# A change to a kernel

A Trainium2 kernel in raw Bass. Each change is traced through the code before it is run; then its result is given, and at the end why.

## The inputs

From the reference program:

~~~python
kernel_name = 'mk_adaln_ffn_d2_seqx_r4_b8ac17'
~~~

The reference program's inputs, by name, type and shape:

~~~text
x: float32 [32, 64, 512]
itok_B_1_198: int32 [32]
itok_B_0_7: int32 [32]
fside_8xS_0: float32 [8, 64]
L0_cond_weights: float32 [200, 64, 64]
L0_ffn_W_r: float32 [8, 512]
L0_ffn_b_r: float32 [8]
L0_ffn_W1: float32 [2048, 512]
L0_ffn_b1: float32 [2048]
L0_ffn_W2: float32 [512, 2048]
L0_ffn_b2: float32 [512]
L0_ffn_A1: float32 [8, 8, 512]
L0_ffn_B1: float32 [8, 2048, 8]
L0_ffn_A2: float32 [8, 8, 2048]
L0_ffn_B2: float32 [8, 512, 8]
L1_cond_weights: float32 [8, 64, 64]
L1_ffn_gate_w: float32 [512, 8]
L1_ffn_w_gate: float32 [8, 512, 352]
L1_ffn_w_up: float32 [8, 512, 352]
L1_ffn_w_down: float32 [8, 352, 512]
L1_ffn_sw_gate: float32 [512, 704]
L1_ffn_sw_up: float32 [512, 704]
L1_ffn_sw_down: float32 [704, 512]
~~~

## The kernel

This version passes the check below. Parts that the changes do not touch are left out, as marked.

~~~python
from contextlib import ExitStack
import concourse.bass as bass
from concourse import mybir
F32 = mybir.dt.float32
F32R = mybir.dt.float32r
BF16 = mybir.dt.bfloat16
I32 = mybir.dt.int32
ALU = mybir.AluOpType
ACT = mybir.ActivationFunctionType
AX = mybir.AxisListType
P = 128
D = 512
DC = D // P
SEQ = 64
E = 8
SUP = 512
TPS = SUP // P
LORA_SCALE = 2.0
def adaln_ffn(nc, x, itok0, itok1, side, cond0, router0, router0_b, w1b, b1, b2, b2s,
              cond1, gate1, wgu1, wdn1, sgu1, sdn1, out):
    N = x.shape[0]
    J = N // P
    NS = N // SUP
    FT = w1b.shape[0]
    ER = router0.shape[1] - E
    assert ER % E == 0
# ... lines 27 to 38 left out
    WT = (DC + 1) * P + ER
    WROW = w1b.shape[2]
    UR = ER + 2 * E
# ... lines 42 to 51 left out
    with ExitStack() as top:
        def sem(name):
            return top.enter_context(nc.semaphore(name))
        def tensors(stack):
            return lambda name, shape, dt=F32: stack.enter_context(nc.sbuf_tensor(name, shape, dt))
# ... lines 57 to 62 left out
        zero16 = sb("zero16", [P, SUP], BF16)
# ... lines 64 to 85 left out
        b2s_hi = sb("b2s_hi", [P, D], F32R)
        b2s_lo = sb("b2s_lo", [P, D], F32R)
        b2_rows = sb("b2_rows", [P, D])
        bias1 = sb("bias1", [P, FT])
        rb_rows = sb("rb_rows", [P, E])
# ... lines 91 to 102 left out
        ur_raw = sb("ur_raw", [P, DC, ER + E])
        ur_hi = sb("ur_hi", [P, DC, UR], F32R)
        u1_lo = sb("u1_lo", [P, DC, ER], F32R)
        early = ExitStack()
        b2s_raw = tensors(early)("b2s_raw", [P, D])
        early.close()
        lg_t = sb("lg_t", [2 * E, SUP])
        lg = sb("lg", [P, J, 2, E])
        rt = {"oh0": oh_base, **{n: sb(f"rt_{n}", [P, J, E]) for n in ("l", "p", "q", "oh1")}}
        rc = {n: sb(f"rc_{n}", [P, J]) for n in ("m", "s")}
# ... lines 113 to 116 left out
        h0 = [sb(f"h0{u}", [P, SUP]) for u in range(2)]
# ... lines 118 to 172 left out
        sh_u = sb("sh_u", [HALF, SUP])
        sh_g = sb("sh_g", [P, SUP])
        sh_hi = sb("sh_hi", [P, SH, SUP], F32R)
        sh_lo = sb("sh_lo", [P, FULL, SUP], F32R)
        lgt1 = sb("lgt1", [2 * E, SUP])
        shared.close()
        routed = ExitStack()
        sb = tensors(routed)
        eg_hi = sb("eg_hi", [P, 2, DC, 2 * H1], F32R)
        eg_lo = sb("eg_lo", [P, 2, DC, 2 * H1], F32R)
        xg = [sb(f"xg{u}", [P, D]) for u in range(2)]
        e_raw = sb("e_raw", [P, DC * 2 * H1 + HC * D])
        ed_hi = sb("ed_hi", [P, 2, HC, D], F32R)
        ed_lo = sb("ed_lo", [P, 2, HC, D], F32R)
        xg_hi = sb("xg_hi", [P, DC, P], F32R)
        xg_lo = sb("xg_lo", [P, DC, P], F32R)
        xg_f = sb("xg_f", [P, DC * P])
        rs = sb("rs", [P, H1])
        ru = sb("ru", [P, H1])
        rg = sb("rg", [P, HC * P])
        xg += [sb(f"xg{u}", [P, D]) for u in range(2, 4)]
        rgt_hi = sb("rgt_hi", [P, HC, P], F32R)
        rgt_lo = sb("rgt_lo", [P, HC, P], F32R)
        rgt_f = sb("rgt_f", [P, HC * P])
        yt = [sb(f"yt{u}", [P, D]) for u in range(4)]
        routed.close()
        l1.close()
        const_set = sem("const_set")
# ... lines 201 to 207 stand in the diff
        u1_done = sem("u1_done")
        u1_read = sem("u1_read")
        w01t_done = sem("w01t_done")
        mexp_ok = sem("mexp_ok")
        mt_done = sem("mt_done")
        mt_read = sem("mt_read")
        z_ok = sem("z_ok")
        warm = sem("warm")
        bd_zero = sem("bd_zero")
        split_small = sem("split_small")
        x_in_s = [sem(f"x_in_s{u}") for u in range(2)]
        cond_done = sem("cond_done")
        xt_hi_done = sem("xt_hi_done")
        xt_lo_done = sem("xt_lo_done")
        xt_st = [sem(f"xt_st{u}") for u in range(2)]
        rch = sem("rch")
        r_max = sem("r_max")
        r_exp = sem("r_exp")
        w01_ok = sem("w01_ok")
        wt_sb = sem("wt_sb")
        wrow_st = sem("wrow_st")
        w2_hi_done = sem("w2_hi_done")
        w2_lo_done = sem("w2_lo_done")
        w1_in = [sem(f"w1_in{u}") for u in range(2)]
        w1_hi_done = sem("w1_hi_done")
        w1_lo_done = sem("w1_lo_done")
        w1_st = [sem(f"w1_st{u}") for u in range(2)]
        w1s_in = [sem(f"w1s_in{u}") for u in range(2)]
# ... lines 236 to 341 left out
        def half_of(k):
            return slice(k * J // 2, (k + 1) * J // 2)
# ... lines 344 to 355 left out
        def load_block(eng, n, j, h, landed):
            at = (n * TPS + j) * 2 + h
            b = eng.value_load(it_row[0][0:1, at:at + 1], min_val=0, max_val=cond0.shape[0] // SEQ - 1)
            eng.dma_start(bd[h * SEQ:(h + 1) * SEQ, n * TPS + j, h * SEQ:(h + 1) * SEQ],
                          cond0[bass.ds(b * SEQ, SEQ), :]).then_inc(landed, 16)
# ... lines 361 to 370 left out
        def _(sp):
# ... lines 372 to 377 left out
            def load_bd(n):
                for j in range(TPS // 2 if n == 2 else TPS):
                    load_block(sp, n, j, 0, bd_in[n][0])
# ... lines 381 to 478 left out
            zero32 = zero16[:].bitcast(F32)
# ... lines 480 to 511 left out
            for s in range(NS - 2):
                store_acc(s)
            sp.wait_ge(slot_st, 16 * 2 * J)
            sp.dma_start(slot_tab[:], slot_d.rearrange("(t p) o -> t p o", p=P)).then_inc(slot_in, 16)
            for s in range(NS - 2, NS):
                store_acc(s)
            for e in range(1, E):
                load_expert(e)
            sp.wait_ge(out_st, 16 * NS)
            sp.wait_ge(zero_st, 16 * 4)
            sp.wait_ge(y_st, 16 * SLOT_TILES)
        @block.gpsimd
        def _(pool):
            pool.sem_inc(w1_lo_done, 2)
            nc.gpsimd.memset(ident[:], 0.0).then_inc(const_set, 1)
            nc.gpsimd.memset(ident16[:], 0.0).then_inc(const_set, 1)
            nc.gpsimd.iota(rev8[:], pattern=[[-1, E]], base=E, channel_multiplier=0,
                           allow_small_or_imprecise_dtypes=True).then_inc(const_set, 1)
            nc.gpsimd.memset(zero16[:], 0.0).then_inc(const_set, 1)
            nc.gpsimd.memset(ones16[:], 1.0).then_inc(const_set, 1)
            nc.gpsimd.iota(tok_id[:], pattern=[[P, J]], base=0, channel_multiplier=1).then_inc(const_set, 1)
            pool.wait_ge(const_set, 6)
            nc.gpsimd.affine_select(out=tri[:], in_=ones16[:], compare_op=ALU.is_gt, fill=0.0,
                                    base=0, pattern=[[1, P]], channel_multiplier=-1).then_inc(const_set, 1)
            nc.gpsimd.affine_select(out=ident[:], in_=ident[:], compare_op=ALU.not_equal, fill=1.0,
                                    base=0, pattern=[[-1, P]], channel_multiplier=1).then_inc(const_set, 1)
            nc.gpsimd.affine_select(out=ident16[:], in_=ident16[:], compare_op=ALU.not_equal, fill=1.0,
                                    base=0, pattern=[[-1, P]], channel_multiplier=1).then_inc(const_set, 1)
# ... lines 540 to 546 stand in the diff
                        load_block(pool, n, j, 0, bd_in[n][1])
            def low_w1(i, u):
                pool.wait_ge(w1_hi_done, i + 1)
                nc.gpsimd.tensor_tensor(w_hl[u][:, WT:WT + ER], w_raw[u][:, WT - ER:WT],
                                        w_hl[u][:, WT - ER:WT].bitcast(F32), ALU.subtract)
                nc.gpsimd.tensor_tensor(w_hl[u][:, WT + ER:2 * WT], w_raw[u][:, 0:WT - ER],
                                        w_hl[u][:, 0:WT - ER].bitcast(F32), ALU.subtract).then_inc(w1_lo_done, 1)
            for f in range(FT):
                low_w1(f, f % 2)
            with pool.Fori(0, J) as j:
                for h in range(2):
                    load_matrix(pool, cw1, 1, SEQ, cw1_in[h], j, h)
            pool.wait_ge(g_done, 2 + (NS - 1) * FT)
            def load_s(n):
                u = n % 2
                if n < DC:
                    for k in range(2):
                        pool.dma_start(s_raw[u][:, k * HP:(k + 1) * HP],
                                       sgu1[n * P:(n + 1) * P, k * HP:(k + 1) * HP]).then_inc(s_in[u], 16)
                else:
                    q = 2 * (n - DC)
                    pool.dma_start(s_raw[u][:, 0:D], sdn1[q * P:(q + 1) * P, :]).then_inc(s_in[u], 16)
                    if q + 1 < FULL:
                        pool.dma_start(s_raw[u][:, D:2 * D], sdn1[(q + 1) * P:(q + 2) * P, :]).then_inc(s_in[u], 16)
                    else:
                        for k in range(2):
                            pool.dma_start(s_raw[u][k * HALF:(k + 1) * HALF, D:2 * D], sdn1[FULL * P:HP, :])\
                                .then_inc(s_in[u], 16)
# ... lines 575 to 581 left out
            for n in range(2, DC + SH // 2):
                if n - 2 < DC and n % 2 == 0:
                    pool.wait_ge(sg_lo_done[0], n // 2)
                elif n - 2 < DC:
                    pool.wait_ge(s_hi_done, n - 1)
                    hi, lo, raw = shared_halves(n - 2)
                    nc.gpsimd.tensor_tensor(lo, raw, hi.bitcast(F32), ALU.subtract).then_inc(sg_lo_done[1], 1)
                    pool.wait_ge(sg_lo_done[1], n // 2)
                else:
                    pool.wait_ge(s_hi_done, n - 1)
                    hi, lo, raw = shared_halves(n - 2)
                    nc.gpsimd.tensor_tensor(lo, raw, hi.bitcast(F32), ALU.subtract).then_inc(sd_lo_done, 1)
                    pool.wait_ge(sd_lo_done, n - 1 - DC)
                load_s(n)
            for n in range(DC + SH // 2 - 2, DC + SH // 2):
                pool.wait_ge(s_hi_done, n + 1)
                hi, lo, raw = shared_halves(n)
                nc.gpsimd.tensor_tensor(lo, raw, hi.bitcast(F32), ALU.subtract).then_inc(sd_lo_done, 1)
# ... lines 600 to 621 left out
            def x_low(t):
                pool.wait_ge(xg_f_done, t + 1)
                nc.gpsimd.tensor_tensor(xg_lo[:].rearrange("p c n -> p (c n)"), xg_f[:],
                                        xg_hi[:].rearrange("p c n -> p (c n)").bitcast(F32), ALU.subtract)\
# ... lines 626 to 631 left out
            def g_low(t):
                pool.wait_ge(rgt_f_done, t + 1)
                nc.gpsimd.tensor_tensor(rgt_lo[:].rearrange("p c n -> p (c n)"), rgt_f[:],
                                        rgt_hi[:].rearrange("p c n -> p (c n)").bitcast(F32), ALU.subtract)\
                    .then_inc(rgt_lo_done, 1)
            pool.wait_ge(xc_st, 16 * NS)
            pool.wait_ge(zero_st, 16 * 4)
            pool.wait_ge(slot_ok, 1)
            pool.wait_ge(gu_done, NS * SH)
            gather(0)
            gather(1)
            nc.gpsimd.memset(rg[:, H1:HC * P], 0.0).then_inc(rg_zero, 1)
            x_low(0)
            products(0)
            x_low(1)
            pool.wait_ge(sy_done, NS * TPS)
            for t in range(2, 5):
                gather(t)
            for t in range(SLOT_TILES):
                g_low(t)
                if t + 1 < SLOT_TILES:
                    products(t + 1)
                if t + 2 < SLOT_TILES:
                    x_low(t + 2)
                if t + 5 < SLOT_TILES:
                    gather(t + 5)
                if t:
                    scatter_add(t - 1)
            scatter_add(SLOT_TILES - 1)
        @block.scalar
        def _(act):
            act.sem_inc(h1_done, 2)
# ... lines 664 to 671 stand in the diff
                             (b2_rows[:], b2[0:1, :].partition_broadcast(P))):
                act.dma_start(dst, src).then_inc(small_in, 16)
            def high_w2(f):
                act.wait_ge(w1_in[f % 2], 16 * (f // 2 + 1))
                if f == KEEP:
                    for u in range(2):
                        act.wait_ge(xt_st[u], 32)
                nc.scalar.copy(w2_hi[:, f, :], w_raw[f % 2][:, WT:WROW]).then_inc(w2_hi_done, 1)
            def high_w1(f):
                u = f % 2
                act.wait_ge(w1_in[u], 16 * (f // 2 + 1))
                if f >= 2:
                    act.wait_ge(w1_st[u], 16 * (f // 2))
                    act.wait_ge(d_done, f)
                    act.wait_ge(h1_done, f + 1)
                nc.scalar.copy(w_hl[u][:, 0:WT], w_raw[u][:, 0:WT]).then_inc(w1_hi_done, 1)
            def high_x(n):
                for c in range(DC):
                    act.wait_ge(cond_done, 1 + n * DC + c + 1)
                    nc.scalar.copy(xt_of(n)[0][:, c, :], ps_y[:, c, :]).then_inc(xt_hi_done, 1)
            def logits_and_u1(n):
                act.wait_ge(u1_done, n + 1)
                act.wait_ge(lgt_done, n)
                nc.scalar.copy(lg_t[:], ps_h[ER:UR, n % 2, :]).then_inc(lgt_cp, 1)
                nc.scalar.copy(u1t[0:ER, n * SUP:(n + 1) * SUP], ps_h[0:ER, n % 2, :])
                nc.scalar.copy(u1t[ER:P, n * SUP:(n + 1) * SUP], ps_h[0:ER, n % 2, :]).then_inc(u1_read, 1)
            def exps(k):
                js = half_of(k)
                act.wait_ge(r_max, k + 1)
                nc.scalar.activation(rt["q"][:, js], rt["l"][:, js], ACT.Exp).then_inc(r_exp, 1)
            def masks(s):
                for k, m in enumerate((m_base, m_step)):
                    act.wait_ge(mt_done, 2 * s + k + 1)
                    nc.scalar.copy(m[:, s * SUP:(s + 1) * SUP], mask_bank(s, k)).then_inc(mt_read, 1)
            def rho_rows(k):
                act.wait_ge(w01t_done, k + 1)
                nc.scalar.copy(rho_t[k][:], ps_u[0:J // 2, 1, 0:P]).then_inc(wt_sb, 1)
# ... lines 709 to 728 stand in the diff
                act.wait_ge(a_done, i + 1)
                act.wait_ge(g_done, i + 1)
                nc.scalar.activation(h0[u][:], ps_h[:, u, :], ACT.Gelu_apprx_tanh, bias=b).then_inc(h0_done, 1)
                if sums is not None:
                    move_sums(sums)
                act.wait_ge(z_done, i + 3)
                act.wait_ge(g1_done, i + 1)
                nc.scalar.activation(h1[u][:], ps_h[:, u, :], ACT.Gelu_apprx_tanh, bias=b).then_inc(h1_done, 1)
            for f in range(FT):
                gelus(f, f, f % 2)
                if f + 2 < FT:
# ... lines 740 to 745 stand in the diff
                    jj = s * TPS + j
                    act.wait_ge(y_done, 1 + jj + 1)
                    nc.scalar.activation(t[:], ps_y[:, j, :], ACT.Copy, scale=w01[:, 0, jj:jj + 1])\
                        .then_inc(y_moved, 1)
            for s in range(1, NS):
                for f in range(FT):
                    if s == 1 and f == 1:
                        rho_rows(1)
                    gelus(s * FT + f, f, f % 2, s - 1 if f == 1 else None)
                    if s + 1 < NS and f == 1:
                        masks(s + 1)
            through(act, l0_over, 5)
            def high_s(n):
                u = n % 2
                act.wait_ge(s_in[u], 32 * (n // 2 + 1) + (16 if n == DC + SH // 2 - 1 else 0))
                hi, lo, raw = shared_halves(n)
                nc.scalar.copy(hi, raw).then_inc(s_hi_done, 1)
            def rows_step(s, k):
                if k in (2, 3):
                    for c in (2 * k - 4, 2 * k - 3):
                        act.wait_ge(xt1_done, s * DC + c + 1)
                        if s >= 2:
                            act.wait_ge(gu_done, (s - 1) * SH)
                        nc.scalar.copy(xs_hi[s % 2][:, c, :], ps_u[:, c % 2, :]).then_inc(xs_hi_done, 1)
                if k == 4:
                    act.wait_ge(lg1_done, s + 1)
                    if s:
                        act.wait_ge(lgt1_done, s)
# ... lines 774 to 776 left out
            nc.scalar.activation(c1["m"][:], zero16[:, 0:J], ACT.Silu)
# ... lines 778 to 804 left out
            def x_high(t, first=False):
                act.wait_ge(xgt_done, t + 1)
                nc.scalar.copy(xg_hi[:].rearrange("p c n -> p (c n)"), ps_u[:, 0, :]).then_inc(xg_hi_done, 1)
                if not first:
                    act.wait_ge(xg_lo_done, t)
                nc.scalar.copy(xg_f[:], ps_u[:, 0, :]).then_inc(xg_f_done, 1)
            def silu(t, u, first=False):
                if not first:
# ... lines 813 to 818 left out
            def g_high(t, first=False):
                act.wait_ge(rgt_done, t + 1)
                nc.scalar.copy(rgt_hi[:].rearrange("p c n -> p (c n)"), ps_u[:, 1, 0:HC * P]).then_inc(rgt_hi_done, 1)
                if not first:
# ... lines 823 to 830 left out
            def copies(t, n, stored, nxt=True, nxt2=True):
                u = n % 2
                if nxt:
                    silu(t + 1, 1 - u)
                g_high(t, first=stored is None and n == 0)
                if nxt:
                    up(t + 1, 1 - u)
                if nxt2:
                    x_high(t + 2)
                weigh(t, n, stored)
            x_high(0, first=True)
            silu(0, 0, first=True)
            up(0, 0)
            x_high(1)
            act.wait_ge(sy_done, NS * TPS)
            for t in range(4):
                copies(t, t, None)
            with act.Fori(1, (SLOT_TILES - 2) // 4) as m:
                for n in range(4):
                    copies(m * 4 + n, n, (m * 4 + n - 3) * 16)
            for t in range((SLOT_TILES - 2) // 4 * 4, SLOT_TILES):
                copies(t, t % 4, (t - 3) * 16, t + 1 < SLOT_TILES, t + 2 < SLOT_TILES)
        @block.vector
        def _(dve):
            dve.sem_inc(xt_lo_done, 4)
            dve.sem_inc(g_done, 2)
            dve.sem_inc(g1_done, 2)
            nc.vector.memset(bd[:], 0.0).then_inc(bd_zero, 1)
# ... lines 859 to 876 stand in the diff
            def logits(n):
                dve.wait_ge(lgt_done, n + 1)
                link(nc.vector.tensor_copy(lg[:, n * TPS:(n + 1) * TPS].rearrange("p j k e -> p (j k e)"),
                                           ps_u[:, 0, lgt_at(n):lgt_at(n + 1)]))
                dve.sem_inc(lu_done, 1)
            count = [0]
            def link(ins):
                count[0] += 1
                ins.then_inc(rch, 1)
                dve.wait_ge(rch, count[0])
# ... lines 887 to 893 stand in the diff
                if bias is not None:
# ... lines 895 to 900 stand in the diff
                link(tt(p, q, over_e(s), ALU.mult))
            def choose(rt, rc, k, w, js=slice(0, J)):
                p, q, m, oh = (t[:, js] for t in (rt["p"], rt["q"], rc["m"], rt[f"oh{k}"]))
                width = js.stop - js.start
                link(nc.vector.tensor_reduce(w, p, AX.X, ALU.max))
                link(tt(q, p, over_e(w), ALU.is_equal))
                link(tt(q, q, rev8[:].unsqueeze(1).to_broadcast([P, width, E]), ALU.mult))
                link(nc.vector.tensor_reduce(m, q, AX.X, ALU.max))
                link(tt(oh, q, over_e(m), ALU.is_equal))
                if k == 0:
                    link(nc.vector.tensor_scalar(q, p, 1.0, None, ALU.add))
                    link(tt(q, q, oh, ALU.mult))
                    link(tt(p, p, q, ALU.subtract))
            def spread_masks(s, to):
                js = slice(s * TPS, (s + 1) * TPS)
                for k, oh in enumerate((oh_base, oh_step)):
# ... lines 917 to 927 stand in the diff
                link(tt(oh_step[:, js], rt["oh1"][:, js], oh_base[:, js], ALU.subtract))
            def place_z(n):
                s, k = n // 2, n % 2
                z, cols = (z_base, z_step)[k][:, s % 2, :], slice(s * SUP, (s + 1) * SUP)
                dve.wait_ge(mt_read, n + 1)
                dve.wait_ge(u1_read, s + 1)
                link(tt(zf[k][:], u1t[:, cols], (m_base, m_step)[k][:, cols], ALU.mult))
                link(nc.vector.tensor_copy(z, zf[k][:]))
                tt(z[ER:P], zf[k][ER:P, :], z[ER:P].bitcast(F32), ALU.subtract).then_inc(z_ok, 1)
            def low_w2(f):
                dve.wait_ge(w2_hi_done, f + 1)
# ... lines 939 to 956 stand in the diff
                n = i * G_OPS
                dve.wait_ge(h1_done, i + 3)
                tt(h1[u][:], h1[u][:], wb[:, v, :], ALU.mult).then_inc(gch, 1)
                dve.wait_ge(h0_done, i + 1)
                dve.wait_ge(gch, n + 1)
                tt(h0[u][:], h0[u][:], h1[u][:], ALU.add).then_inc(gch, 1)
                dve.wait_ge(d_done, i + 1)
                dve.wait_ge(gch, n + 2)
                nc.vector.tensor_copy(g_hi[u][:], h0[u][:]).then_inc(gch, 1)
                dve.wait_ge(gch, n + 3)
                tt(g_lo[u][:], h0[u][:], g_hi[u][:].bitcast(F32), ALU.subtract).then_inc(g_done, 1)
                if sums is not None:
                    add_sums(sums, range(TPS // 2, TPS))
                nc.vector.tensor_copy(g1_hi[u][:], h1[u][:]).then_inc(gch, 1)
                dve.wait_ge(gch, n + 4)
                tt(g1_lo[u][:], h1[u][:], g1_hi[u][:].bitcast(F32), ALU.subtract).then_inc(g1_done, 1)
            def bias_rows(s):
                dve.wait_ge(xres_in, (s + 1) * 16 * TPS)
                for j in range(TPS):
                    jj = s * TPS + j
                    last = nc.vector.scalar_tensor_tensor(out=xres[:, j, :], in0=b2_rows[:], scalar=wsum[:, jj:jj + 1],
                                                          in1=xres[:, j, :], op0=ALU.mult, op1=ALU.add)
                last.then_inc(xb_done, 1)
            def low_rank(s):
                dve.wait_ge(d_done, 2 + (s + 1) * FT)
                cols = slice(s * SUP, (s + 1) * SUP)
                tt(zz[:], ps_u[:, 0, :], m_base[:, cols], ALU.mult).then_inc(ech, 1)
# ... lines 984 to 990 left out
                tt(z2_lo[:], zz[:], z2_hi[:].bitcast(F32), ALU.subtract).then_inc(z2_ok, 1)
# ... lines 992 to 995 left out
            def add_sums(s, js):
                dve.wait_ge(xb_done, s + 1)
                for j in js:
# ... lines 999 to 1002 left out
            for s in range(NS):
                v = s % 2
                dve.wait_ge(wb_in[v], (s // 2 + 1) * 16)
                if s == 0:
                    for f in range(FT):
                        hidden_tile(f, v, f % 2)
                        if f + 2 < FT:
# ... lines 1010 to 1012 left out
                            low_w2(f + 2)
                        if f == 1:
                            route(1)
# ... lines 1016 to 1032 left out
            def diagonals(s):
                u = s % 2
                for h in range(2):
                    rows = slice(h * SEQ, (h + 1) * SEQ)
# ... lines 1037 to 1043 left out
            def low_s(n):
                dve.wait_ge(s_hi_done, n + 1)
                hi, lo, raw = shared_halves(n)
                tt(lo, raw, hi.bitcast(F32), ALU.subtract).then_inc(sg_lo_done[0], 1)
            def rows_step(s, k):
# ... lines 1049 to 1059 left out
                elif k < 4:
                    for c in (2 * k - 4, 2 * k - 3):
                        dve.wait_ge(xs_hi_done, s * DC + c + 1)
                        tt(xs_lo[s % 2][:, c, :], ps_u[:, c % 2, :], xs_hi[s % 2][:, c, :].bitcast(F32),
                           ALU.subtract).then_inc(xs_lo_done, 1)
# ... lines 1065 to 1068 left out
            def route_tokens(k):
                if k == 0:
                    dve.wait_ge(lg1_read, NS)
                    softmax(q1, c1, lg1[:], None, r1_max, r1_exp)
# ... lines 1073 to 1114 left out
            def place_tokens(ca, xa, xb_, tot):
                oh0, oh1 = q1["oh0"][:], q1["oh1"][:]
                link(tt(xb_[:], xa[:], ex["t"][:], ALU.subtract))
                link(nc.vector.tensor_scalar(xb_[:], xb_[:], float(P), None, ALU.mult))
                link(tt(ca[:], ca[:], tot, ALU.subtract))
# ... lines 1120 to 1127 left out
            def split_expert(e, u, k):
# ... lines 1129 to 1136 left out
                elif k == 1:
                    dve.wait_ge(e_ch, 2 * e + 1)
                    for c in range(DC):
                        tt(eg_lo[:, u, c], raw_g[:, c], eg_hi[:, u, c].bitcast(F32), ALU.subtract)
# ... lines 1141 to 1144 left out
                else:
                    dve.wait_ge(e_ch, 2 * e + 2)
                    for c in range(full):
                        tt(ed_lo[:, u, c], raw_d[:, c], ed_hi[:, u, c].bitcast(F32), ALU.subtract)
                    tt(ed_lo[0:tail, u, full], raw_t, ed_hi[0:tail, u, full].bitcast(F32), ALU.subtract)\
# ... lines 1150 to 1156 left out
            tt(gate_hl[:, :, 1, :], gate_raw[:], gate_hl[:, :, 0, :].bitcast(F32), ALU.subtract).then_inc(gate_done, 1)
# ... lines 1158 to 1163 left out
            for s in range(NS):
                for q in range(SH):
# ... lines 1166 to 1179 left out
                    if o < FULL:
                        tt(sh_lo[:, o, :], sh_g[:], sh_hi[:, o, :].bitcast(F32), ALU.subtract).then_inc(slo_done, 1)
                    else:
                        tt(sh_hi[HALF:P, o, :], sh_g[HALF:P, :], sh_hi[HALF:P, o, :].bitcast(F32), ALU.subtract)\
# ... lines 1184 to 1211 left out
                        for k in ((0, 1), (2,), (3,), ())[j]:
                            split_expert(0, 0, k)
            for e in range(1, E):
                dve.wait_ge(e_in, 48 * (e + 1))
                if e >= 2:
                    tiles = dve.value_load(last_tile[0:1, e:e + 1], min_val=0, max_val=SLOT_TILES)
                    dve.wait_ge(ry_done, 1 + tiles)
                for k in range(4):
                    split_expert(e, e % 2, k)
        @block.tensor
        def _(pe):
            mm = nc.tensor.matmul
            def logit_rows(n):
                pe.wait_ge(lgt_cp, n + 1)
                pe.wait_ge(lu_done, n)
                for j in range(TPS):
                    at = lgt_at(n, j)
                    last = nc.tensor.transpose(ps_u[:, 0, at:at + 2 * E], lg_t[:, j * P:(j + 1) * P],
                                               ident[0:2 * E, 0:2 * E])
                last.then_inc(lgt_done, 1)
            def keep_warm(bank, count):
                for _ in range(count):
                    mm(bank, zero16[:, 0:P], zero16[:], start=True, stop=True)
            pe.sem_inc(z_done, 2)
            pe.sem_inc(d_done, 2)
            opened(pe, cond_done, y_done, ry_done)
            pe.wait_ge(const_set, 9)
            keep_warm(ps_h[:, 0, :], 30)
# ... lines 1240 to 1248 stand in the diff
                        logit_rows(between)
                    pe.wait_ge(xt_lo_done, n * DC + c + 1)
                    for j in range(TPS):
                        last = mm(ps_y[:, c, j * P:(j + 1) * P], x_in[u][:, j, c * P:(c + 1) * P],
                                  bd[:, n * TPS + j, :], start=True, stop=True)
                    last.then_inc(cond_done, 1)
            def router_and_u1(n):
                o, (hi, lo) = ps_h[:, n % 2, :], xt_of(n)
                pe.wait_ge(xt_lo_done, 4 + (n + 1) * DC)
                if n == 0:
                    pe.wait_ge(split_small, 5)
                if n >= 2:
                    pe.wait_ge(lgt_cp, n - 1)
                    pe.wait_ge(u1_read, n - 1)
                for c in range(DC):
                    mm(o[0:UR], ur_hi[:, c, :], hi[:, c, :], start=(c == 0), stop=False, skip_group_check=True)
                    mm(o[0:UR], ur_hi[:, c, :], lo[:, c, :], start=False, stop=False, skip_group_check=True)
                    last = mm(o[0:ER], u1_lo[:, c, :], hi[:, c, :], start=False, stop=(c == DC - 1),
                              skip_group_check=True)
                last.then_inc(u1_done, 1)
            def rho_rows(k):
                pe.wait_ge(w01_ok, k + 1)
                nc.tensor.transpose(ps_u[0:J // 2, 1, 0:P], rho[:, half_of(k)], ident[:]).then_inc(w01t_done, 1)
            def masks(s):
                if s == 2:
                    pe.wait_ge(wt_sb, 2)
                for k in range(2):
                    pe.wait_ge(mexp_ok, 2 * s + k + 1)
                    expanded = mexp_first[k][:, s * TPS:(s + 1) * TPS] if s < 2 else mexp_next[k][:]
                    for j in range(TPS):
                        last = mm(mask_bank(s, k)[:, j * P:(j + 1) * P], expanded[:, j], ident16[:],
                                  start=True, stop=True)
                    last.then_inc(mt_done, 1)
            def w_chunk(u, half, c):
                at = half * (WT + ER) + c * P
# ... lines 1284 to 1294 left out
            def hidden_z(s, u):
                pe.wait_ge(z_ok, 2 * s + 1)
                zb = z_base[:, s % 2, :]
                mm(ps_h[:, u, :], w_chunk(u, 0, DC), zb, start=False, stop=False)
                mm(ps_h[:, u, :], w_chunk(u, 1, DC), zb, start=False, stop=True).then_inc(a_done, 1)
            def hidden(i, s, v, u, n):
                hidden_x(i, v, u, n)
                hidden_z(s, u)
            def second(i, s, u):
                pe.wait_ge(h0_done, i + 1)
                chunk = lambda half, c: w_chunk(u, half, c)
                pe.wait_ge(z_ok, 2 * (s + 1))
                zs = z_step[:, s % 2, :]
                mm(ps_h[:, u, :], chunk(0, DC), zs, start=False, stop=False, skip_group_check=True)
                mm(ps_h[:, u, :], chunk(1, DC), zs, start=False, stop=True, skip_group_check=True)\
                    .then_inc(z_done, 1)
            def down(i, f, u, half, s=0):
                first = isinstance(f, int) and f == 0
                if half == 0:
                    pe.wait_ge(g_done, i + 3)
                    if s == 0:
                        pe.wait_ge(w2_lo_done, i + 1)
                kw = dict(stop=False, skip_group_check=True)
                sl = lambda t: t[:, bass.ds(f, 1), :].rearrange("p a n -> p (a n)")
                for j in range(half * 2, half * 2 + 2):
                    cols = slice(j * P, (j + 1) * P)
                    if first and s:
                        which = (y_moved, y_read)[half]
# ... lines 1323 to 1330 stand in the diff
                a2 = w_hl[1 - u][:, WT - ER:WT + ER]
                if half == 1:
                    pe.wait_ge(g1_done, i + 3)
                hi, lo = ((g_hi, g_lo), (g1_hi, g1_lo))[half]
                if first and s in (1, 2):
                    pe.wait_ge(mt_read, 2 * s + 3 + half)
                mm(ps_u[:, half, :], a2, hi[u][:], start=first, **kw)
                last = mm(ps_u[:, half, :], a2, lo[u][:], start=False, **kw)
                if half == 1:
                    last.then_inc(d_done, 1)
            def step(i, s, v, f, u, n):
                hidden(i, s, v, u, n)
                down(i - 1, f - 1, 1 - u, 0, s)
                second(i, s, u)
                down(i - 1, f - 1, 1 - u, 1, s)
            def sums_end(s):
                pe.wait_ge(z2_ok, s + 1)
                for j in range(TPS):
                    cols = slice(j * P, (j + 1) * P)
                    mm(ps_y[:, j, :], z2_hi[:, cols], b2s_hi[:], start=False, stop=False, skip_group_check=True)
                    mm(ps_y[:, j, :], z2_hi[:, cols], b2s_lo[:], start=False, stop=False, skip_group_check=True)
                    mm(ps_y[:, j, :], z2_lo[:, cols], b2s_hi[:], start=False, stop=True, skip_group_check=True)\
                        .then_inc(y_done, 1)
            def super_tile(s, v):
                base = s * FT
                rows = (s - 1) * (FT // 2) + 1
                if s:
                    hidden_x(base + 1, v, 1, rows)
                hidden_z(s, 1)
                second(base, s, 0)
                if s:
                    sums_end(s - 1)
# ... lines 1363 to 1369 stand in the diff
                with pe.Fori(1, FT // 2) as m:
                    for u in range(2):
                        step(m * 2 + (base + u), s, v, m * 2 + u, u, m + rows if s else None)
                if s + 1 < NS:
                    if s + 1 >= 2:
                        pe.wait_ge(xt_in[1 - v], 16 * 2 * DC)
                    hidden(base + FT, s + 1, 1 - v, 0, rows + FT // 2)
                else:
                    pe.wait_ge(w1s_in[0], 16 * (rows + FT // 2))
                    pe.wait_ge(h1_done, base + FT + 2)
                    keep_warm(ps_h[:, 0, :], 8)
                down(base + FT - 1, FT - 1, 1, 0, s)
                down(base + FT - 1, FT - 1, 1, 1, s)
# ... lines 1383 to 1391 stand in the diff
            pe.wait_ge(lgt_cp, 3)
            pe.wait_ge(u1_read, 3)
# ... lines 1394 to 1404 stand in the diff
            keep_warm(ps_h[:, 0, :], 12)
            sums_end(NS - 1)
            through(pe, l0_over, 5)
            def rows_step(s, k):
                u = s % 2
                if k < 2:
                    pe.wait_ge(acc_in[s], 16)
                    pe.wait_ge(bdq_done, 2 * (s + 1))
                    if k == 0 and s:
                        pe.wait_ge(lg1_read, s)
                    for j in (2 * k, 2 * k + 1):
                        if j >= 2:
                            pe.wait_ge(xc_done, s * TPS + j - 1)
                        mm(ps_u[:, j % 2, :], bdq[u][:, j, :], acc[:, s * TPS + j, :], start=True, stop=True)\
                            .then_inc(c1_done, 1)
                elif k < 4:
                    pe.wait_ge(xc_done, (s + 1) * TPS)
                    for c in (2 * k - 4, 2 * k - 3):
                        if c >= 2:
                            pe.wait_ge(xs_lo_done, s * DC + c - 1)
                        for j in range(TPS):
                            last = nc.tensor.transpose(ps_u[:, c % 2, j * P:(j + 1) * P],
                                                       xc[:, j, c * P:(c + 1) * P], ident[:])
                        last.then_inc(xt1_done, 1)
                elif k == 4:
                    pe.wait_ge(gate_done, 2)
                    pe.wait_ge(xs_lo_done, (s + 1) * DC)
# ... lines 1432 to 1442 left out
            def gate_up_shared(s, q):
# ... lines 1444 to 1448 left out
                for k, o in ((0, ps_h[:, q % 2, :]), (1, ps_y[:, q % 2, :]))[0:2 if t < FULL else 1]:
                    at = (k * FULL + t) * P if t < FULL else 2 * FULL * P
                    cols = slice(at, at + P)
# ... lines 1452 to 1458 left out
            def down_shared(s, j):
# ... lines 1460 to 1463 left out
                cols = slice(j * P, (j + 1) * P)
# ... lines 1465 to 1501 left out
            def turn_x(t, u, n, first=False):
                pe.wait_ge(xg_in[u], n)
                if not first:
# ... lines 1505 to 1558 left out
            turn_x(0, 0, 16, first=True)
# ... lines 1560 to 1622 left out
~~~

## The check

Each version is built for the chip and then run in the instruction-level simulator with its race detector on. The run must end, and the outputs must be finite and agree with the reference within bounds. A version can fail by a data race, a semaphore race, a deadlock, NaN or inf, wrong values, a read of memory that it has not written, or a refusal by the build. The simulator fills memory that was never written with NaN and refuses most reads of bytes that still belong to an earlier tile.

## Change 1, to the kernel above

~~~diff
--- before.py
+++ after.py
@@ -201,7 +201,7 @@
         small_in = sem("small_in")
         it_in = sem("it_in")
         bd_in = [[sem(f"bd_in{s}{h}") for h in range(2)] for s in range(NS)]
-        bd_in_act = sem("bd_in_act")
+        bd_in_act = [sem(f"bd_in_act{s}") for s in range(2)]
         lgt_done = sem("lgt_done")
         lgt_cp = sem("lgt_cp")
         lu_done = sem("lu_done")
@@ -540,7 +540,7 @@
             pool.wait_ge(it_in, 32)
             pool.wait_ge(bd_zero, 1)
             for n in range(NS):
-                for j in range(TPS // 2 if n == 0 else TPS):
+                for j in range(TPS // 2 if n < 2 else TPS):
                     load_block(pool, n, j, 1, bd_in[n][1])
                 if n == 2:
                     for j in range(TPS // 2, TPS):
@@ -664,8 +664,9 @@
             act.dma_start(ur_raw[:], router0.rearrange("(c p) n -> p c n", p=P)).then_inc(small_in, 16)
             act.wait_ge(it_in, 32)
             act.wait_ge(bd_zero, 1)
-            for j in range(TPS // 2, TPS):
-                load_block(act, 0, j, 1, bd_in_act)
+            for s in range(2):
+                for j in range(TPS // 2, TPS):
+                    load_block(act, s, j, 1, bd_in_act[s])
             for dst, src in ((b2s_raw[:], b2s),
                              (rb_rows[:], router0_b[0:1, :].partition_broadcast(P)),
                              (bias1[:], b1),
@@ -709,20 +710,19 @@
             high_x(0)
             high_x(1)
             logits_and_u1(0)
-            high_x(2)
             high_w1(0)
             logits_and_u1(1)
+            high_x(2)
+            exps(0)
             high_x(3)
-            high_w2(0)
             high_w1(1)
             logits_and_u1(2)
-            exps(0)
-            high_w2(1)
+            nc.scalar.activation(h0[0][:], zero16[:], ACT.Gelu_apprx_tanh).then_inc(warm, 1)
+            logits_and_u1(3)
             rho_rows(0)
             masks(0)
-            logits_and_u1(3)
-            masks(1)
-            nc.scalar.activation(h0[0][:], zero16[:], ACT.Gelu_apprx_tanh).then_inc(warm, 1)
+            high_w2(0)
+            high_w2(1)
             act.wait_ge(warm, 1)
             def gelus(i, f, u, sums=None):
                 b = bias1[:, f:f + 1]
@@ -740,6 +740,7 @@
                     high_w2(f + 2)
                     high_w1(f + 2)
                 if f == 1:
+                    masks(1)
                     exps(1)
             def move_sums(s):
                 for j, t in enumerate(zf):
@@ -859,18 +860,20 @@
             for u in range(2):
                 nc.vector.memset(bdq[u][:], 0.0).then_inc(bdq_zero, 1)
             dve.wait_ge(const_set, 9)
-            dve.wait_ge(small_in, 16 * 5)
-            nc.vector.tensor_copy(ur_hi[:, :, 0:ER + E], ur_raw[:]).then_inc(split_small, 1)
-            nc.vector.tensor_copy(b2s_hi[:], b2s_raw[:]).then_inc(split_small, 1)
-            dve.wait_ge(split_small, 2)
-            nc.vector.tensor_tensor(ur_hi[:, :, ER + E:UR], ur_raw[:, :, ER:ER + E],
-                                    ur_hi[:, :, ER:ER + E].bitcast(F32), ALU.subtract).then_inc(split_small, 1)
-            nc.vector.tensor_tensor(u1_lo[:], ur_raw[:, :, 0:ER], ur_hi[:, :, 0:ER].bitcast(F32), ALU.subtract)\
-                .then_inc(split_small, 1)
-            nc.vector.tensor_tensor(b2s_lo[:], b2s_raw[:], b2s_hi[:].bitcast(F32), ALU.subtract).then_inc(split_small, 1)
-            def low_x(n):
+            def split_constants():
+                dve.wait_ge(small_in, 16 * 5)
+                nc.vector.tensor_copy(ur_hi[:, :, 0:ER + E], ur_raw[:]).then_inc(split_small, 1)
+                nc.vector.tensor_copy(b2s_hi[:], b2s_raw[:]).then_inc(split_small, 1)
+                dve.wait_ge(split_small, 2)
+                nc.vector.tensor_tensor(ur_hi[:, :, ER + E:UR], ur_raw[:, :, ER:ER + E],
+                                        ur_hi[:, :, ER:ER + E].bitcast(F32), ALU.subtract).then_inc(split_small, 1)
+                nc.vector.tensor_tensor(u1_lo[:], ur_raw[:, :, 0:ER], ur_hi[:, :, 0:ER].bitcast(F32), ALU.subtract)\
+                    .then_inc(split_small, 1)
+                nc.vector.tensor_tensor(b2s_lo[:], b2s_raw[:], b2s_hi[:].bitcast(F32), ALU.subtract)\
+                    .then_inc(split_small, 1)
+            def low_x(n, cs=range(DC)):
                 hi, lo = xt_of(n)
-                for c in range(DC):
+                for c in cs:
                     dve.wait_ge(xt_hi_done, n * DC + c + 1)
                     nc.vector.tensor_tensor(lo[:, c, :], ps_y[:, c, :], hi[:, c, :].bitcast(F32),
                                             ALU.subtract).then_inc(xt_lo_done, 1)
@@ -887,7 +890,7 @@
             def over_e(col):
                 return col.unsqueeze(2).to_broadcast([P, col.shape[1], E])
             tt = nc.vector.tensor_tensor
-            def softmax(rt, rc, parts, bias, r_max, r_exp, js=slice(0, J), turn=1):
+            def softmax(rt, rc, parts, bias, r_max, r_exp, js=slice(0, J), turn=1, meanwhile=lambda: None):
                 l, p, q, m, s = (t[:, js] for t in (rt["l"], rt["p"], rt["q"], rc["m"], rc["s"]))
                 width = js.stop - js.start
                 link(tt(p, parts[:, js, 0, :], parts[:, js, 1, :], ALU.add))
@@ -895,6 +898,7 @@
                     link(tt(p, p, bias.unsqueeze(1).to_broadcast([P, width, E]), ALU.add))
                 link(nc.vector.tensor_reduce(m, p, AX.X, ALU.max))
                 tt(l, p, over_e(m), ALU.subtract).then_inc(r_max, 1)
+                meanwhile()
                 dve.wait_ge(r_exp, turn)
                 link(nc.vector.tensor_reduce(m, q, AX.X, ALU.add))
                 link(nc.vector.reciprocal(s, m))
@@ -917,11 +921,14 @@
                     nc.vector.tensor_scalar(to[k].rearrange("p j (a e) -> p j a e", e=E),
                                             oh[:, js].unsqueeze(2).to_broadcast([P, TPS, P // E, E]),
                                             LORA_SCALE, None, ALU.mult).then_inc(mexp_ok, 1)
-            def route(k):
+            def route(k, split=False):
                 js = half_of(k)
-                softmax(rt, rc, lg[:], rb_rows[:], r_max, r_exp, js, k + 1)
+                softmax(rt, rc, lg[:], rb_rows[:], r_max, r_exp, js, k + 1,
+                        meanwhile=lambda: low_x(2, range(2, DC)) if split else None)
                 for c in range(2):
                     choose(rt, rc, c, w01[:, c, js], js)
+                    if split:
+                        low_x(3, range(2 * c, 2 * c + 2))
                 link(nc.vector.reciprocal(rho[:, js], w01[:, 0, js]))
                 tt(rho[:, js], w01[:, 1, js], rho[:, js], ALU.mult).then_inc(w01_ok, 1)
                 tt(wsum[:, js], w01[:, 0, js], w01[:, 1, js], ALU.add)
@@ -939,18 +946,18 @@
                 tt(w2_lo[:, f, :], w_raw[f % 2][:, WT:WROW], w2_hi[:, f, :].bitcast(F32), ALU.subtract)\
                     .then_inc(w2_lo_done, 1)
             low_x(0)
+            split_constants()
             low_x(1)
-            low_x(2)
             logits(0)
-            low_x(3)
+            low_x(2, range(0, 2))
             logits(1)
-            route(0)
+            route(0, split=True)
             for s in range(2):
                 spread_masks(s, [m[:, s * TPS:(s + 1) * TPS] for m in mexp_first])
-            low_w2(0)
             logits(2)
             place_z(0)
             place_z(1)
+            low_w2(0)
             low_w2(1)
             logits(3)
             def hidden_tile(i, v, u, sums=None):
@@ -1240,9 +1247,9 @@
             def cond_x(n, between=None):
                 u = n % 2
                 pe.wait_ge(bd_in[n][0], 16 * (TPS // 2 if n == 2 else TPS))
-                if n == 0:
-                    pe.wait_ge(bd_in_act, 16 * (TPS // 2))
-                pe.wait_ge(bd_in[n][1], 16 * (TPS, TPS + TPS // 2)[n == 2] if n else 16 * (TPS // 2))
+                if n < 2:
+                    pe.wait_ge(bd_in_act[n], 16 * (TPS // 2))
+                pe.wait_ge(bd_in[n][1], 16 * (TPS // 2, TPS // 2, TPS + TPS // 2, TPS)[n])
                 pe.wait_ge(x_in_s[u], (n // 2 + 1) * 16)
                 for c in range(DC):
                     if c == 2 and between is not None:
@@ -1323,8 +1330,10 @@
                         pe.wait_ge(which, (s - 1) * TPS // 2 + j - half * 2 + 1)
                     if first and s == 0 and j == 0:
                         pe.wait_ge(wt_sb, 1)
+                        pe.wait_ge(mt_read, 2)
+                        pe.wait_ge(lu_done, NS)
+                    if first and s == 0 and j == TPS // 2:
                         pe.wait_ge(mt_read, 4)
-                        pe.wait_ge(lu_done, NS)
                     mm(ps_y[:, j, :], g_hi[u][:, cols], sl(w2_hi), start=first, **kw)
                     mm(ps_y[:, j, :], g_hi[u][:, cols], sl(w2_lo), start=False, **kw)
                     mm(ps_y[:, j, :], g_lo[u][:, cols], sl(w2_hi), start=False, **kw)
@@ -1363,7 +1372,7 @@
                 if s == 1:
                     rho_rows(1)
                 second(base + 1, s, 1)
-                if s in (1, 2):
+                if s + 1 < NS:
                     masks(s + 1)
                 down(base, 0, 0, 0, s)
                 down(base, 0, 0, 1, s)
@@ -1383,9 +1392,10 @@
             cond_x(0)
             cond_x(1)
             router_and_u1(0)
-            cond_x(2, between=0)
             router_and_u1(1)
-            cond_x(3, between=1)
+            logit_rows(0)
+            cond_x(2, between=1)
+            cond_x(3)
             router_and_u1(2)
             router_and_u1(3)
             logit_rows(2)
@@ -1394,11 +1404,10 @@
             hidden_x(0, 0, 0, None)
             rho_rows(0)
             masks(0)
-            logit_rows(3)
             pe.wait_ge(lgt_cp, 4)
             pe.wait_ge(u1_read, 4)
             hidden_x(1, 0, 1, None)
-            masks(1)
+            logit_rows(3)
             hidden_z(0, 0)
             for s in range(NS):
                 super_tile(s, s % 2)
~~~

### Trace

1. Hunks, in order.
- `bd_in_act` becomes two semaphores.
- Pool loads half of block row 1 for n=1.
- ACT issues two `load_block` groups, s=0 and s=1.
- ACT prologue is reordered: `high_x`, `exps(0)`, `high_w1`, `logits_and_u1`, warm Gelu into `h0[0]`, `rho_rows(0)`, `masks(0)`, `high_w2`.
- ACT `masks(1)` moves into the f==1 tail of the first `gelus` loop.
- DVE: `split_constants()` becomes a function, and `low_x` takes a column range.
- DVE: `softmax` gets `meanwhile`, and `route(0, split=True)` interleaves `low_x(2)` and `low_x(3)`.
- DVE: `low_w2(0)` moves after `place_z`.
- PE: the `cond_x` waits change, and in `down` the `mt_read` wait becomes 2 at j=0 and 4 at j=2.
- PE: `masks(s+1)` is now also issued for s=0, in `super_tile`.
- PE: the prologue order of `logit_rows` and `cond_x` changes.

2. Block loads. For n=1, pool issues j=0,1 on `bd_in[1][1]`, giving 32. ACT issues j=2,3 on `bd_in_act[1]`, giving 32. PE waits 16*(TPS//2)=32 on each. The tuple `(TPS // 2, TPS // 2, TPS + TPS // 2, TPS)[n]` gives 32, 32, 96, 64. For n=2, pool issues four h=1 blocks plus two h=0 blocks, which is 96. Each wait is the full count of its own semaphore, so completion order among the DMAs does not matter. The counts agree.

3. `split_constants` after `low_x(0)`: can `b2s_raw` be overwritten early? Its stack is closed before `lg_t` is allocated, so `lg_t` may occupy its bytes. `lg_t` is first written in `logits_and_u1(0)` behind `u1_done` 1, from `router_and_u1(0)`, which has `pe.wait_ge(split_small, 5)`. All five split operations are complete by then. ACT and PE do not need `split_small` before `low_x(0)`, so no cycle arises.

4. Prologue order through `cond_x(3)`. `xt_lo_done` starts at 4.
- `cond_x(2)` needs 9..12, which `low_x(0)` and `low_x(1)` supply.
- At c=2 it runs `logit_rows(1)`, needing `lgt_cp` 2 and `lu_done` 1. ACT `logits_and_u1(1)` precedes `high_x(2)` and needs `lgt_done` 1, from `logit_rows(0)`, which PE now issues before `cond_x(2)`. DVE `logits(0)` precedes `low_x(2, range(0, 2))`.
- `cond_x(3)` needs 13 and 14 from those two columns, then 15 and 16 from `meanwhile`. That runs after `r_max`, and its `xt_hi_done` 11 and 12 come from `high_x(2)`, ahead of `exps(0)` on ACT.
- `low_x(3, ...)` needs `high_x(3)`, which follows `exps(0)`; DVE reaches `choose` after `r_exp` 1.

This stretch finishes.

5. From the routers on. `router_and_u1(2)` needs `xt_lo_done` 16 and `router_and_u1(3)` needs 20; both arrive from `route(0, split=True)`. `logits_and_u1(2)` needs `lgt_done` 2, already there. `logit_rows(2)` needs `lu_done` 2 from `logits(1)`. `logits_and_u1(3)` needs `lgt_done` 3. ACT then does `rho_rows(0)` and `masks(0)`, so `mt_read` is 2, which is all that `place_z(0)` and `place_z(1)` require (n+1 = 1, 2). `high_w2(0)` and `high_w2(1)` follow, feeding `low_w2`. `logit_rows(3)` now follows `hidden_x(1, 0, 1, None)`; DVE takes `logits(3)` after `low_w2(1)`, bringing `lu_done` to 4. The body of `hidden_x` is left out. Nothing printed blocks here.

6. PSUM reuse: the `mask_bank` body is left out. The new waits, 2 before j=0 and 4 before j=2, suggest that `masks(0)` uses the first two `ps_y` banks and `masks(1)` the other two. On that reading the waits cover the bank reuse, but the bank numbers cannot be confirmed.

7. Now the moved `masks(1)` on ACT: who needs it, and does ACT reach it? ACT runs `gelus(0)`, `high_w2(2)`, `high_w1(2)`, `gelus(1)`, `high_w2(3)`, `high_w1(3)`, and only then, under `if f == 1:`, `masks(1)`. For f=2, `high_w1` asks `d_done` 2, present from `pe.sem_inc(d_done, 2)`, and `h1_done` 3, from the initial 2 plus `gelus(0)`. It passes.

For f=3, `act.wait_ge(d_done, f)` asks `d_done` 3.

8. Who raises `d_done` to 3? Only `if half == 1: last.then_inc(d_done, 1)` at the end of `down`; the count agrees with `low_rank`'s `2 + (s + 1) * FT`. The first such call is `down(base, 0, 0, 1, s)` in `super_tile(0, 0)`. There half=1 gives j=2,3, `first` is true and s=0. At j=2 the line `if first and s == 0 and j == TPS // 2: pe.wait_ge(mt_read, 4)` stands ahead of every matmul of that half, hence ahead of the increment.

`mt_read` is 2 from `masks(0)`. Values 3 and 4 come only from ACT's `masks(1)`, behind `high_w1(3)`. So ACT waits for `d_done` 3 while PE waits for `mt_read` 4.

9. Could something release it? PE's own `masks(1)` sits before `down` and only raises `mt_done`; `mt_read` is raised by ACT's copies. The call is skipped only if FT ≤ 3, but `pe.Fori(1, FT // 2)` as a loop over pairs, with peeled tiles 0, 1 and later ones, implies FT of at least 4. In the removed order `masks(1)` ran before `gelus(0)`, so this cycle is new. DVE cannot help: it stops at the latest in `hidden_tile(2)`, on `d_done` 3. Each engine's waits are taken in program order, so no schedule avoids the cycle.

10. Remaining places. The `lu_done` NS wait at j=0 is met by `logits(3)`, ahead of `hidden_tile`. The warm Gelu writes `h0[0]` before `gelus(0)`, on the same engine, with `act.wait_ge(warm, 1)` between. `low_w2(0)` still reads `w_raw[0]` before any tile needs `w2_lo_done` 1.

11. Weighing: no race or bad read follows from the printed lines before the first `down`. The ACT–PE cycle, `d_done` 3 against `mt_read` 4, is certain on every schedule. The forecast is a deadlock in the first super tile.

Verdict before the run: it deadlocks (chance of passing: 3 in 100).

### Result

The version deadlocked.

~~~text
DeadlockException: Deadlock detected!
simulate(): machine quiescent with 45 timeline(s) still parked — deadlock:
  core 0 I-1953: parked on SemWait { wait: SyncWait { sync_type: semaphore, id: 162, ant_name: Some("d_done"), wait_mode: sem_ge_imm, wait_value: Some(3), wait_reg: None }, receive_overhead_ns: 4 }
  core 0 I-2982: parked on SemWait { wait: SyncWait { sync_type: semaphore, id: 135, ant_name: Some("r_exp"), wait_mode: sem_ge_imm, wait_value: Some(2), wait_reg: None }, receive_overhead_ns: 7 }
  core 0 I-318: parked on SemWait { wait: SyncWait { sync_type: semaphore, id: 144, ant_name: Some("w1_lo_done"), wait_mode: sem_ge_imm, wait_value: Some(6), wait_reg: None }, receive_overhead_ns: 0 }
[cut]
~~~

## Trying a fix

Steps 7 to 9 found it. The message's `d_done` 3 is ACT's wait in `high_w1(3)`; `r_exp` 2 is DVE's, inside `route(1)`. Reading `masks(1)` after `gelus(1)` but before `high_w1(3)` supplies `mt_read` 4; before `gelus(1)`, PE's `second(1, 0, 1)` would starve for `h0_done` 2.

~~~diff
--- before.py
+++ after.py
@@ -737,9 +737,10 @@
             for f in range(FT):
                 gelus(f, f, f % 2)
+                if f == 1:
+                    masks(1)
                 if f + 2 < FT:
                     high_w2(f + 2)
                     high_w1(f + 2)
                 if f == 1:
-                    masks(1)
                     exps(1)
             def move_sums(s):
~~~

After `gelus(1)`, PE has passed `second(1, 0, 1)` and can issue `masks(1)`; ACT's copies bring `mt_read` to 4, `down` raises `d_done` to 3, and `high_w1(3)` and `exps(1)` follow. No count changes. The remaining risk is a fault that the deadlock hid: the left-out `mask_bank` may place the masks in other banks than the split waits assume, and left-out `place_z` calls come later. A pass is likely. Chance of passing: 85 in 100.

The patched version passed the check.

The run confirms that with `masks(1)` read ahead of `high_w1(3)` every wait is met and the outputs agree; the patched version was not run on a chip. The patch cures the fault and keeps the change. It gives up only the old place of `high_w2(3)` and `high_w1(3)`, which now stand behind two mask copies. The forecast's doubt about `mask_bank` rested on left-out lines, and no run tested the split `mt_read` waits alone.

## Why change 1 failed

The deciding rule, from the code: each engine meets its waits in program order, so a wait must not stand ahead of the increment that its own release depends on. Before the change, ACT ran `masks(1)` in its prologue, ahead of every `gelus` call. The same cycle would hang a chip; the Trainium skill's page "Debugging Trainium Hangs" names an unsatisfiable set of semaphore waits as a usual cause (not run).

The trace in hindsight. Steps 7 and 8 and the cycle in step 9 decided it and hold. Step 9's claim that DVE cannot release the cycle is borne out: DVE stopped in `route(1)`, before `hidden_tile(2)`. The step named the wrong wait for `hidden_tile(2)`, though: `dve.wait_ge(h1_done, i + 3)` stands ahead of the wait on `d_done` there and asks for 5, while the initial 2 and `gelus(0)` and `gelus(1)` give only 4. DVE could therefore not have reached `d_done` 3 in that tile, which leaves the finding unchanged. Its inference that FT is at least 4 is supported too, because `high_w1(3)` runs only for an f + 2 below FT. Step 6 guessed the `mask_bank` layout and step 5 could not see the body of `hidden_x`; the finding rests on neither.

To carry over. When a mask copy is moved into a loop behind calls that wait on another engine's progress, list the waits ahead of its new place on that engine. Then check whether the increment each one needs lies behind a wait for that same copy.
